# A change to a kernel

A Trainium2 kernel in raw Bass. Each change is traced through the code before it is run; then its result is given, and at the end why.

## The inputs

From the reference program:

~~~python
kernel_name = 'mk_xattn_ffn_d4_seqx_r8_cc85b9'
~~~

The reference program's inputs, by name, type and shape:

~~~text
x: float32 [32, 64, 128]
ctx_1024: float32 [32, 64, 128]
mask_Bx1xSxS2_ik0: int32 [32, 1, 64, 64]
L0_ffn_w1: float32 [512, 128]
L0_ffn_conv_w: float32 [512, 1, 3]
L0_ffn_conv_b: float32 [512]
L0_ffn_w2: float32 [128, 512]
L1_xattn_Wk: float32 [128, 128]
L1_xattn_Wq: float32 [128, 128]
L1_xattn_Wv: float32 [128, 128]
L1_xattn_Wu: float32 [128, 128]
L1_xattn_bu: float32 [128]
L1_ffn_Wg: float32 [128, 8]
L1_ffn_bg: float32 [8]
L1_ffn_W1: float32 [8, 128, 512]
L1_ffn_b1: float32 [8, 512]
L1_ffn_W2: float32 [8, 512, 128]
L1_ffn_b2: float32 [8, 128]
L2_xattn_Wq: float32 [16, 128, 8]
L2_xattn_Wk: float32 [16, 128, 8]
L2_xattn_Wv: float32 [16, 128, 8]
L2_xattn_Wo: float32 [128, 128]
L2_xattn_bo: float32 [128]
L2_ffn_phi: float32 [128, 64, 32]
L2_ffn_W: float32 [64, 128, 128]
L2_ffn_b: float32 [64, 128]
L3_xattn_Wq: float32 [128, 128]
L3_xattn_bq: float32 [128]
L3_xattn_Wk: float32 [128, 128]
L3_xattn_bk: float32 [128]
L3_xattn_Wv: float32 [128, 128]
L3_xattn_bv: float32 [128]
L3_xattn_Wo: float32 [128, 128]
L3_xattn_bo: float32 [128]
L3_ffn_proj_w: float32 [6, 128]
L3_ffn_anchors: float32 [6, 6]
L3_ffn_routing_temp: float32 []
L3_ffn_w1: float32 [6, 128, 64]
L3_ffn_w2: float32 [6, 64, 128]
~~~

## The kernel

This version passes the check below. Parts that the changes do not touch are left out, as marked.

~~~python
from contextlib import ExitStack
import concourse.bass as bass
from concourse import mybir
F32 = mybir.dt.float32
BF16 = mybir.dt.bfloat16
I32 = mybir.dt.int32
ALU = mybir.AluOpType
ACT = mybir.ActivationFunctionType
AX = mybir.AxisListType
B, S, D = 32, 64, 128
N = B * S
T = N // 128
G = 4
TILES = 39
# ... lines 15 to 22 left out
        self.nc, self.name, self.ctx, self.own = nc, name, ExitStack(), []
# ... lines 24 to 38 left out
class Norm:
    def __init__(self, nc, core, st, name, banks, by_quarters=False):
        self.nc, self.core, self.banks, self.by_quarters = nc, core, banks, by_quarters
# ... lines 42 to 54 left out
    def normalise(self, dve, g):
# ... lines 56 to 61 left out
        for t in (4 * g, 4 * g + 1):
            nc.vector.tensor_scalar(xn[:, t, :], x[:, t, :], self.meanvar[:, t, 0:1], self.rstd[:, t:t + 1],
                                    ALU.subtract, ALU.mult).then_inc(self.xn_v, 1)
# ... lines 65 to 67 left out
    def take_v(self, dve, g):
        dve.wait_ge(self.turned_done, g + 1)
        out, own = self.rows(g) if self.by_quarters else (self.core.xnT[:, 512 * g:512 * g + 512], self.banks[g])
# ... lines 71 to 82 left out
    def take_a(self, act, g):
        act.wait_ge(self.turned_done, g + 1)
        out, own = self.rows(g) if self.by_quarters else (self.core.xnT[:, 512 * g:512 * g + 512], self.banks[g])
        self.nc.scalar.activation(out, own, ACT.Copy).then_inc(self.xnT_a, 1)
# ... lines 87 to 93 left out
class Queries:
    def __init__(self, nc, core, st, w, norm, banks, kT, own_values, values, ring):
        self.nc, self.core, self.w, self.norm, self.banks = nc, core, w, norm, banks
# ... lines 97 to 99 left out
    def ask(self, pe, g):
        self.norm.ready(pe, g)
        self.nc.tensor.matmul(self.banks[g], self.w["Wq"][:], self.core.xnT[:, 512 * g:512 * g + 512], start=True, stop=True).then_inc(self.q_made, 1)
# ... lines 103 to 108 left out
    def lay_apart(self, pool):
        nc, T_, DK = self.nc, T, 8
        apart = self.values.rearrange("p (t m b g d) -> p t m b g d", t=T_, m=8, b=2, g=2)
        nc.gpsimd.memset(self.values, 0.0).then_inc(self.zeroed, 1)
        pool.wait_ge(self.zeroed, 1)
        for g in range(2):
            rows = slice(64 * g, 64 * g + 64)
            own = self.own_values[rows].rearrange("p (t b m d) -> p b t m d", b=2, m=8, d=DK)
            for b in range(2):
                nc.gpsimd.tensor_copy(apart[rows, :, :, b, g, :], own[:, b]).then_inc(self.zeroed, 1)
# ... lines 119 to 121 left out
    def lay(self, g, copy):
        apart = self.values.rearrange("p (t m b g d) -> p t m b g d", t=T, m=8, b=2, g=2)
        rows = slice(64 * g, 64 * g + 64)
        own = self.own_values[rows].rearrange("p (t b m d) -> p b t m d", b=2, m=8, d=8)
        for b in range(2):
            copy(apart[rows, :, :, b, g, :], own[:, b]).then_inc(self.zeroed, 1)
    def spread(self, t):
        return spread_heads(self.nc, self.core, self.kT, self.ring[t % 4], t)
def spread_heads(nc, core, kT, out, t):
    own = kT[:, 128 * t:128 * t + 128].unsqueeze(1).broadcast_to([128, 8, 128])
# ... lines 132 to 184 left out
def warp(nc, core):
    ctxT, xnT, R = core.ctxT, core.xnT, 16
    W = S + 1
    costs_dram = nc.dram_tensor("costs", [B, S, S], F32, kind="Internal").ap()
    with Step(nc, "warp") as st:
# ... lines 190 to 225 left out
        core.bit_meanvar = core.gates[:].rearrange("p t e -> p (t e)")[:, 0:2 * T].rearrange("p (t n) -> p t n", n=2)
# ... lines 227 to 244 left out
        quarter = lambda q: slice(32 * q, 32 * q + 32)
        by_head = lambda bank: bank[:].rearrange("p b s -> p (b s)").rearrange("p (q h d) -> p h d q", q=4, h=8)
        by_row = costs_dram.rearrange("(t h) i j -> h i t j", h=2)
        @block.sync
        def _(sp):
# ... lines 250 to 252 left out
            for q in range(4):
                sp.wait_ge(cost_out[q], 32)
                sp.dma_start(mine[quarter(q)], costs_dram[:, R * q:R * q + R, :]).then_inc(cost_in[q], 16)
# ... lines 256 to 260 left out
        def _(pool):
# ... lines 262 to 269 left out
            nc.gpsimd.tensor_tensor(rest[:, 0, :], core.conv_bias[:], core.bias_parts[:], ALU.subtract).then_inc(part_step, 1)
# ... lines 271 to 273 left out
            nc.gpsimd.tensor_tensor(rest[:, 1, :], rest[:, 0, :], parts[:, 0, :], ALU.subtract).then_inc(part_step, 1)
# ... lines 275 to 281 left out
            low, mid = slice(64, 65), slice(32, 33)
# ... lines 283 to 287 left out
            nc.gpsimd.tensor_tensor(core.biases[:], core.biases[:], core.bias16[:], ALU.subtract).then_inc(split_step, 1)
            pool.wait_ge(split_step, 2)
            nc.gpsimd.tensor_copy(core.bias16[mid], core.biases[mid]).then_inc(split_step, 1)
            nc.gpsimd.tensor_copy(core.bias16[low], core.biases[low]).then_inc(split_step, 1)
            pool.wait_ge(split_step, 4)
            nc.gpsimd.tensor_tensor(core.biases[low], core.biases[low], core.bias16[low], ALU.subtract).then_inc(split_step, 1)
            pool.wait_ge(split_step, 5)
            nc.gpsimd.tensor_copy(core.bias16[low], core.biases[low])
        @block.scalar
        def _(act):
            for k in range(2):
                half = slice(1024 * k, 1024 * k + 1024)
                nc.scalar.activation(xsq[:, half], xnT[:, half], ACT.Square).then_inc(xsq_done, 1)
# ... lines 301 to 311 left out
            nc.scalar.activation(cq.rearrange("p q b k -> p b q k"), ctxT[:].rearrange("p (b q k) -> p b q k", q=4, k=16),
                                 ACT.Copy).then_inc(cq_done, 1)
            act.wait_ge(core.loaded["l1"], core.l1["loads"])
            for g in range(G):
                act.wait_ge(part_done, 2 * g + 1)
                nc.scalar.activation(core.l1_asked[:, g, :, 1], by_head(dist_ps[0]), ACT.Copy).then_inc(v_read, 1)
# ... lines 318 to 321 left out
                nc.scalar.activation(by_head_keys[:, g], by_head(dist_ps[1]), ACT.Copy).then_inc(k_read, 1)
            for g in range(G):
                act.wait_ge(keys_turned, g + 1)
                for i in range(2):
                    rows = slice(64 * i, 64 * i + 64)
                    last = nc.scalar.activation(core.l1_values[rows, 8 * g:8 * g + 8, :, i, :],
                                                moved[g % 2][rows].rearrange("p m (b k) -> p b m k", k=16), ACT.Copy)
# ... lines 329 to 338 left out
            nc.scalar.activation(core.biases[:, 2, :], last_bias, ACT.Copy).then_inc(bias_taken, 1)
        @block.tensor
        def _(pe):
            sq = xsq[:].rearrange("p (t h j) -> p t h j", h=2, j=S)
            for k in range(2):
# ... lines 344 to 346 left out
                for t in range(8 * k, 8 * k + 8):
                    for h in range(2):
# ... lines 349 to 351 left out
                        nc.tensor.matmul(o, ctxT[:, tok], xnT[:, tok], start=False, stop=False)
# ... lines 353 to 381 left out
            for n, w in enumerate((core.l3, core.l2)):
                pe.wait_ge(core.loaded[w["name"]], w["loads"])
                of_parity = w["Wv"][:].rearrange("p (m g d) -> p g m d", g=2, d=8)
                for c in range(8):
                    if n or c >= 2:
                        pe.wait_ge(early_taken, 8 * n + c - 1)
                    bank = moved[2 + c % 2][:].rearrange("p k d -> p (k d)")
                    if c < G:
                        last = nc.tensor.matmul(bank, w["Wk"][:], ctxT[:, 512 * c:512 * c + 512], start=True, stop=True)
                    else:
                        for b in range(8):
                            own = ctxT[:, 512 * (c - G) + S * b:512 * (c - G) + S * b + S]
                            for g in range(2):
                                last = nc.tensor.matmul(bank[64 * g:64 * g + 64, 64 * b:64 * b + 64], own, of_parity[:, g], start=True, stop=True)
# ... lines 396 to 421 left out
        def _(dve):
# ... lines 423 to 427 left out
            for k in range(2):
# ... lines 429 to 435 left out
                nc.vector.tensor_tensor(q, q, a, ALU.subtract).then_inc(cost_step, 1)
                dve.wait_ge(cost_step, n + 2)
                nc.vector.scalar_tensor_tensor(r, c, 2.0, r, ALU.subtract, ALU.mult).then_inc(cost_step, 1)
# ... lines 439 to 452 left out
            nc.vector.tensor_scalar(scaled, scaled, ROUND, 1.0, ALU.subtract, ALU.min).then_inc(clipped, 1)
# ... lines 454 to 466 left out
            for i in range(S):
                q, r = divmod(i, R)
                P = quarter(q)
                if r == 0:
                    if q:
                        dve.wait_ge(row_done, i)
                        nc.vector.tensor_copy(table[P, 0, :], table[quarter(q - 1), R, :]).then_inc(border_done, 1)
# ... lines 474 to 495 left out
            nc.vector.tensor_tensor(stops16[:, :, 1:S], running16[:, :, 1:S], running16[:, :, 0:S - 1], ALU.subtract).then_inc(rise_done, 1)
            dve.wait_ge(rise_done, 2)
            for k in range(S):
                q, r = divmod(S - 1 - k, R)
                P = quarter(q)
                if k:
                    dve.wait_ge(exit_done, k)
                if r == R - 1 and q < 3:
                    nc.vector.tensor_copy(entries[P, q, r:r + 1], exits[quarter(q + 1), q + 1, 0:1]).then_inc(carried, 1)
# ... lines 505 to 531 left out
def bit_ffn(nc, core):
    H, C = 512, 4
    x, xn = core.x, core.xn
    with Step(nc, "bit") as st:
# ... lines 536 to 568 left out
        norm = Norm(nc, core, st, "ln2", [bank[:] for bank in up] + [turned[:].rearrange("p b s -> p (b s)")], True)
        asked_done = st.sem("asked_done")
        by_head = lambda bank: bank.rearrange("p (q h d) -> p h d q", q=4, h=8)
# ... lines 572 to 575 left out
        def _(pool):
# ... lines 577 to 579 left out
            for t in range(4, T):
                pool.wait_ge(in_lifted, 5 * (t // 4) + t % 4 + 2)
                nc.gpsimd.tensor_scalar(xs[:, t, :], lifted[:, t, :], ROUND, in_scale[:, t:t + 1], ALU.subtract,
# ... lines 583 to 652 left out
        def _(act):
# ... lines 654 to 658 left out
            def take_in(g):
                act.wait_ge(turned_done, g + 1)
                mine = slice(8 * g, 8 * g + 8)
                nc.scalar.activation(inT[:, 1, mine, :], turned[:], ACT.Copy).then_inc(inT_done, 1)
                nc.scalar.activation(inT[:, 0, mine, 1:S], turned[:, :, 0:S - 1], ACT.Copy).then_inc(inT_done, 1)
                nc.scalar.activation(inT[:, 2, mine, 0:S - 1], turned[:, :, 1:S], ACT.Copy).then_inc(inT_done, 1)
# ... lines 665 to 669 left out
            def take_out(t):
# ... lines 671 to 673 left out
                nc.scalar.activation(wholeT[t % 2][:], wholeT_ps[t % 2][:], ACT.Copy).then_inc(wholeT_taken, 1)
# ... lines 675 to 699 left out
            for g in (0, 2):
                act.wait_ge(asked_done, g + 1)
                nc.scalar.activation(core.l1_asked[:, g, :, 0], by_head(norm.banks[g]), ACT.Copy)
        @block.vector
        def _(dve):
            def normalise(g):
                for t in (4 * g, 4 * g + 1):
                    last = nc.vector.tensor_scalar(xn[:, t, :], x[:, t, :], meanvar[:, t, 0:1], rstd[:, t:t + 1],
                                                   ALU.subtract, ALU.mult)
# ... lines 709 to 724 left out
            def settle(t):
                dve.wait_ge(in_lifted, t + 2)
                nc.vector.tensor_scalar(xs[:, t, :], lifted[:, t, :], ROUND, in_scale[:, t:t + 1], ALU.subtract, ALU.mult).then_inc(xs_done, 1)
# ... lines 728 to 793 left out
def attend(nc, core, name, score, value, output, mix_scale, spread, keys, prepared, next_norm, sets=1, loads=(), read=None,
# ... lines 795 to 798 left out
    with Step(nc, name) as st:
# ... lines 800 to 808 left out
        mix = st.ps("mix", [128, 512])
# ... lines 810 to 817 left out
        both = [bank[:].rearrange("p n s -> p (n s)") for bank in scores]
# ... lines 819 to 826 left out
        def _(pool):
            def spread_keys(t):
                if t >= 4:
                    pool.wait_ge(score_done, t - 3)
                spread(keys[t % 4], t).then_inc(keys_done, 1)
# ... lines 832 to 845 left out
        def _(pe):
# ... lines 847 to 861 left out
            def mix_tile(t):
# ... lines 863 to 866 left out
                for m in range(8):
                    j = m % 4
                    last = nc.tensor.matmul(mix[32 * j:32 * j + 32, 128 * (m // 4):128 * (m // 4) + 128], value(t, m),
                                            probT[t % 2][:, m, :], start=True, stop=True, tile_position=(0, 32 * j))
# ... lines 871 to 896 left out
            for g in range(G):
# ... lines 898 to 902 left out
                if read:
                    norm.ready(pe, g)
                    read(pe, g, mix).then_inc(read_done, 1)
        @block.scalar
        def _(act):
            def take_mix(t):
# ... lines 909 to 911 left out
                nc.scalar.activation(mixedT[t % 2][:].rearrange("p i s -> p (i s)"), mix[:, 0:256], ACT.Copy,
# ... lines 913 to 923 left out
            def take_turned(t, j, ready, done):
# ... lines 925 to 927 left out
                nc.scalar.activation(probT[t % 2][:, 4 * j:4 * j + 4, :], turned[j][:], ACT.Copy).then_inc(done, 1)
# ... lines 929 to 952 left out
            if on_act:
                act.wait_ge(read_done, G)
                on_act(act, mix)
        @block.vector
        def _(dve):
# ... lines 958 to 1017 left out
            if on_dve:
                dve.wait_ge(read_done, G)
                on_dve(dve, mix)
# ... lines 1021 to 1023 left out
def l1_attention(nc, core, loads):
    H = 8
    wu, asked, values = core.l1["Wu"], core.l1_asked, core.l1_values
    normed = (core.xn[:].rearrange("p t d -> p (t d)"), core.xnT[:])
    ring = [normed[p // 2][:, 1024 * (p % 2):1024 * (p % 2) + 1024] for p in range(4)]
    def score(out, own, t):
        own = own.rearrange("p (j h s) -> p h j s", j=2, h=H)
# ... lines 1031 to 1040 left out
    def route_group(pe, g, bank):
        if g == 0:
            pe.wait_ge(core.loaded["gate"], 32)
        for t in range(4 * g, 4 * g + 4):
            last = nc.tensor.matmul(bank[:, 8 * t:8 * t + 128], core.xnT[:, 128 * t:128 * t + 128],
                                    core.Wg[:].unsqueeze(1).broadcast_to([128, 16, 8]), start=True, stop=True)
        return last
    def take_gates(dve, bank):
        nc.vector.tensor_tensor(core.gates[:], bank[:, 0:8 * T].rearrange("p (t e) -> p t e", e=8),
# ... lines 1050 to 1059 left out
def choose_two(nc, st, dve, act_half, done, logits, first, weights, E):
# ... lines 1061 to 1086 left out
    nc.vector.tensor_tensor(share[:, 0], top[:, 0], top[:, 1], ALU.subtract).then_inc(act_half[0], 1)
# ... lines 1088 to 1101 left out
    core.moe_w1, core.moe_w2 = room("w1", [128, E, F]), room("w2", [128, E, C * D])
    core.sums = room("sums", [128, 2, 128], BF16)
    core.count, core.block_no, core.lane, core.spare_row = room("count", [128, 128]), room("block_no", [128, 2 * T]), room("lane", [128, 1]), room("spare_row", [128, TILES])
    core.moe_in = life.enter_context(nc.semaphore("moe_in"))
# ... lines 1106 to 1108 left out
def moe(nc, core):
    E, F, C, M = 8, 512, 4, 2 * T
    a, x, xn, xnT = core.a, core.x, core.xn, core.xnT
# ... lines 1112 to 1114 left out
    with Step(nc, "expert") as st:
# ... lines 1116 to 1135 left out
        given = [xnT[:, 128 * r:128 * r + 128] for r in range(RING)]
# ... lines 1137 to 1144 left out
        gap_done, exp_done, either_done, rank_done = st.sem("gap_done"), st.sem("exp_done"), st.sem("either_done"), st.sem("rank_done")
# ... lines 1146 to 1155 left out
        flat = lambda bank: bank[:].rearrange("p c s -> p (c s)")
        norm = Norm(nc, core, st, "ln4", [up[0][:], up[1][:], flat(turned[0]), flat(turned[1])])
        values, ring = core.l1_keys[:].rearrange("p g j h k q -> p (g j h k q)"), core.l1_values[:].rearrange("p b q i k -> p (b q i k)")
        core.l2_values, core.l2_ring = values, [ring[:, 1024 * n:1024 * n + 1024] for n in range(4)]
        core.l2_queries = queries = Queries(nc, core, st, core.l2, norm, [bank[:] for bank in moved + down], core.early[:, 0:N],
# ... lines 1161 to 1181 left out
        def _(pool):
# ... lines 1183 to 1198 left out
            queries.spread(0).then_inc(first_keys, 1)
# ... lines 1200 to 1297 left out
        def _(act):
            act.wait_ge(gap_done, 1)
            nc.scalar.activation(share[:, 1], share[:, 0], ACT.Exp).then_inc(exp_done, 1)
            act.wait_ge(core.moe_in, 112)
            for q in range(4):
                act.wait_ge(equal_done, q + 1)
                nc.scalar.activation(rows[:, 8 * q:8 * q + 8, 1, :], equals[:, 8 * q:8 * q + 8, :], ACT.Copy,
# ... lines 1305 to 1310 left out
            def take_hidden(i):
# ... lines 1312 to 1314 left out
                nc.scalar.activation(hiddenT[i % 2], turned[i % 2][:], ACT.Copy).then_inc(hiddenT_done, 1)
            def prepare_side(n):
# ... lines 1317 to 1319 left out
                nc.scalar.activation(side(k, t), core.ident[:], ACT.Copy, scale=share[:, 3 - k, t:t + 1]).then_inc(side_done, 1)
# ... lines 1321 to 1329 left out
            queries.lay(0, lambda out, own: nc.scalar.activation(out, own, ACT.Copy))
# ... lines 1331 to 1344 left out
        def _(dve):
# ... lines 1346 to 1365 left out
            nc.vector.tensor_tensor(share[:, 0], top[:, 1], top[:, 0], ALU.subtract).then_inc(gap_done, 1)
# ... lines 1367 to 1371 left out
            done(nc.vector.tensor_tensor(starts[:], ends[:], tiles[:], ALU.subtract))
# ... lines 1373 to 1394 left out
            high, low = row_ps[:, 0:TILES], row_ps[:, TILES:2 * TILES]
            done(nc.vector.tensor_scalar(second[:], high, 128.0, None, ALU.mult))
            done(nc.vector.tensor_tensor(held[:], second[:], low, ALU.add))
# ... lines 1398 to 1487 left out
def l3_attention(nc, core):
    E = 6
    def code_group(pe, g, bank):
        if g == 0:
            pe.wait_ge(core.loaded["code"], core.code_loads)
        for t in range(4 * g, 4 * g + 4):
            last = nc.tensor.matmul(bank[:, E * t:E * t + 20 * E], core.xnT[:, 128 * t:128 * t + 128],
                                    core.code_w[:].unsqueeze(1).broadcast_to([128, 20, E]), start=True, stop=True)
        return last
    def take_codes(act, bank):
        nc.scalar.activation(core.code[:], bank[:, 0:T * E].rearrange("p (t e) -> p t e", e=E), ACT.Tanh, scale=1.0 / 0.3)
    head_attention(nc, core, "l3", core.l3, False, core.l3_queries, "ln7", read=code_group, on_act=take_codes)
def soft_moe(nc, core):
    a = core.a
    I, SC, P4 = 8, 256, 4
    with Step(nc, "soft") as st:
# ... lines 1504 to 1506 left out
        spread = [core.l3_ring[:].rearrange("p (t s) -> p t s", t=T), st.sb("spread1", [128, T, SC])]
        comb = core.l3_values[:].rearrange("p (t s) -> p t s", t=T)
        combT = st.sb("combT", [128, 2, T, 128])
# ... lines 1510 to 1512 left out
        low = st.sb("low", [128, 2, SC])
# ... lines 1514 to 1517 left out
        outs = [st.sb(f"outs{n}", [128, 2, 2, 2, D]) for n in range(3)]
        acc = st.sb("acc", [128, T, D])
        own = st.sb("own", [128, I, T])
        neg = st.sb("neg", [128, I, T])
        gap = st.sb("gap", [128, I, T])
# ... lines 1523 to 1525 left out
        slot_ps = [st.ps(f"slot_ps{h}", [128, 2, SC]) for h in range(2)]
        turn_ps = [st.ps(f"turn_ps{n}", [128, 2, 2, 128]) for n in range(2)]
        expert_ps = [st.ps(f"expert_ps{c}", [128, 2, 2, D]) for c in range(2)]
        mix_ps = st.ps("mix_ps", [128, 4, D])
        swap_ps = st.ps("swap_ps", [128, 2, SC])
        W_in = [st.sem(f"W_in{p}") for p in range(2)]
        logit_done, logit_taken = st.sem("logit_done"), st.sem("logit_taken")
        high_step, tall_done, tall_swapped, peak_done = (st.sem("high_step"), st.sem("tall_done"), st.sem("tall_swapped"),
                                                         st.sem("peak_done"))
        own_done, neg_done, gap_done, scale_done = st.sem("own_done"), st.sem("neg_done"), st.sem("gap_done"), st.sem("scale_done")
# ... lines 1536 to 1538 left out
        turn_done, turn_taken = st.sem("turn_done"), st.sem("turn_taken")
        slot_done, slot_taken = st.sem("slot_done"), st.sem("slot_taken")
        expert_done, expert_taken = st.sem("expert_done"), st.sem("expert_taken")
        mix_done, added = st.sem("mix_done"), st.sem("added")
        token_step, put_done = st.sem("token_step"), st.sem("put_done")
        flat = lambda bank: bank[:].rearrange("p a b -> p (a b)")
        flat4 = lambda bank: bank[:].rearrange("p a b s -> p (a b s)")
        norm = Norm(nc, core, st, "ln6", [flat4(turn_ps[0]), flat4(turn_ps[1]), flat(slot_ps[0]), flat(slot_ps[1])])
        kept = core.l1_asked[:].rearrange("p g h j k q -> p (g h j k q)")
        core.l3_queries = queries = Queries(nc, core, st, core.l3, norm, [flat(swap_ps), flat4(expert_ps[0]), flat4(expert_ps[1]), flat(mix_ps)],
                                            kept[:, 0:N], kept[:, N:2 * N], core.l3_values[:], [core.l3_ring[:, 1024 * n:1024 * n + 1024] for n in range(4)])
# ... lines 1550 to 1555 stand in the diff
                if i >= 2:
                    sp.wait_ge(expert_done, 16 * (i - 1))
                    sp.wait_ge(expert_taken, 16 * (i - 1))
                for c in range(2):
                    sp.dma_start(W[i % 2][:, 4 * c:4 * c + 4, :], a["soft_W"][2 * i + c]).then_inc(W_in[i % 2], 16)
                    sp.dma_start(bias[i % 2][:, c, :], a["soft_b_rows"][2 * i + c]).then_inc(W_in[i % 2], 16)
# ... lines 1562 to 1578 stand in the diff
                pe.wait_ge(tall_done, j + 1)
                if j:
                    pe.wait_ge(peak_done, j)
                nc.tensor.matmul(swap_ps[:, 0, :], core.halves[:], tall[:], start=True, stop=True).then_inc(tall_swapped, 1)
            def swap_part(j):
                pe.wait_ge(part_done, j + 1)
                if j:
                    pe.wait_ge(total_done, j)
                nc.tensor.matmul(swap_ps[:, 1, :], core.halves[:], part[:], start=True, stop=True).then_inc(part_swapped, 1)
            def turn(i, k):
# ... lines 1589 to 1591 left out
                for c in range(2):
                    for tt in range(2):
                        last = nc.tensor.transpose(turn_ps[k % 2][:, c, tt, :], comb[:, 2 * k + tt, 128 * c:128 * c + 128],
                                                   core.ident[:])
                last.then_inc(turn_done, 1)
            def fill_slots(i, g):
                u = 8 * i + g
                pe.wait_ge(share_done, 4 * i + g // 2 + 1)
                if g:
                    pe.wait_ge(slot_taken, u)
                else:
                    pe.wait_ge(logit_taken, min(8 * i + 16, 8 * I))
                    if 1 <= i < I - 1:
                        pe.wait_ge(high_step, 7 * i + 14)
                for tt in range(2):
                    t = 2 * g + tt
                    for h in range(2):
                        rows = slice(64 * h, 64 * h + 64)
                        last = nc.tensor.matmul(slot_ps[h][:, tt, :], core.xn[rows, t, :], spread[i % 2][rows, t, :],
                                                start=True, stop=True)
                last.then_inc(slot_done, 1)
            def experts(i, g, c):
# ... lines 1614 to 1616 left out
                pe.wait_ge(slot_taken, u + 1)
                if u:
                    pe.wait_ge(expert_taken, 2 * u - 1 + c)
                for h in range(2):
                    for tt in range(2):
                        for j in range(4):
                            last = nc.tensor.matmul(expert_ps[c][32 * j:32 * j + 32, h, tt, :],
                                                    slots[u % 3][:, h, tt, 128 * c + 32 * j:128 * c + 32 * j + 32],
                                                    W[i % 2][:, 4 * c + j, :], start=True, stop=True, tile_position=(0, 32 * j))
                last.then_inc(expert_done, 1)
            def mix(i, g):
                u = 8 * i + g
                pe.wait_ge(expert_taken, 2 * u + 2)
                pe.wait_ge(turn_taken, 8 * i + g + 1)
                if u:
# ... lines 1632 to 1641 stand in the diff
            for k in range(8):
                logits(0, k)
            logits(1, 0)
            logits(1, 1)
            swap_tall(0)
            for k in range(2, 8):
                logits(1, k)
            turn(0, 0)
            turn(0, 1)
            swap_part(0)
            for k in range(2, 7):
                turn(0, k)
            for i in range(I):
                ahead = i + 1 < I
                if i:
                    experts(i - 1, 7, 0)
                    experts(i - 1, 7, 1)
                    mix(i - 1, 6)
                    swap_part(i)
                if i and ahead:
# ... lines 1662 to 1682 stand in the diff
            norm.turn(pe, 0)
            mix(I - 1, 7)
            norm.turn(pe, 1)
            queries.ask(pe, 0)
            norm.turn(pe, 2)
            pe.wait_ge(expert_taken, 16 * I)
            queries.ask(pe, 1)
            norm.turn(pe, 3)
            queries.ask(pe, 2)
            pe.wait_ge(added, 8 * I)
            queries.ask(pe, 3)
        @block.scalar
        def _(act):
            def take_logits(j, k):
                act.wait_ge(logit_done, 8 * j + k + 1)
                if j >= 2 and k == 0:
                    act.wait_ge(slot_done, 8 * (j - 1))
                nc.scalar.activation(spread[j % 2][:, 2 * k:2 * k + 2, :], slot_ps[k % 2][:], ACT.Copy).then_inc(logit_taken, 1)
            def take_turned(i, k):
                act.wait_ge(turn_done, 8 * i + k + 1)
                nc.scalar.activation(combT[:, :, 2 * k:2 * k + 2, :], turn_ps[k % 2][:], ACT.Copy).then_inc(turn_taken, 1)
            def take_slots(i, g):
                u = 8 * i + g
                act.wait_ge(slot_done, u + 1)
                if u >= 3:
                    act.wait_ge(expert_done, 2 * u - 4)
                for h in range(2):
                    last = nc.scalar.activation(slots[u % 3][:, h], slot_ps[h][:], ACT.Copy)
                last.then_inc(slot_taken, 1)
# ... lines 1712 to 1726 stand in the diff
                nc.scalar.activation(spread[j % 2][:, quarter(k), :], spread[j % 2][:, quarter(k), :], ACT.Exp).then_inc(exp_done, 1)
            for k in range(8):
                take_logits(0, k)
            exp_comb(0, 0)
            exp_comb(0, 1)
            take_logits(1, 0)
            take_logits(1, 1)
            exp_comb(0, 2)
            exp_spread(0, 0)
            exp_comb(0, 3)
            exp_spread(0, 1)
            take_logits(1, 2)
            take_logits(1, 3)
            exp_spread(0, 2)
            exp_spread(0, 3)
            for k in range(4, 8):
                take_logits(1, k)
            for i in range(I):
                ahead = i + 1 < I
                if i and ahead:
                    take_logits(i + 1, 0)
                    take_logits(i + 1, 1)
                for k in range(7):
                    if i and ahead and k + 2 < 8:
                        take_logits(i + 1, k + 2)
                    take_turned(i, k)
                for g in range(8):
                    take_slots(i, g)
                    if g == 0:
                        take_turned(i, 7)
                    if ahead:
# ... lines 1758 to 1767 stand in the diff
                    elif g == 6:
                        norm.shift_rows(act, 0)
            norm.deviate(act, 1)
            norm.shift_rows(act, 1)
            norm.take_a(act, 0)
            norm.deviate(act, 2)
            norm.shift_rows(act, 2)
            norm.take_a(act, 1)
            norm.deviate(act, 3)
# ... lines 1777 to 1780 left out
        def _(pool):
            def lower(j, k):
                pool.wait_ge(peak_done, j + 1)
                pool.wait_ge(comb_done, 4 * j + k + 1)
                nc.gpsimd.tensor_tensor(spread[j % 2][:, quarter(k), :], spread[j % 2][:, quarter(k), :], wide(peak),
                                        ALU.subtract).then_inc(low_done, 1)
            def share(j, k):
                pool.wait_ge(inv_done, j + 1)
                nc.gpsimd.tensor_tensor(spread[j % 2][:, quarter(k), :], spread[j % 2][:, quarter(k), :], wide(inv),
# ... lines 1790 to 1804 left out
            pool.wait_ge(turn_done, 8 * I)
            queries.lay_apart(pool)
            for t in range(4):
                queries.spread(t)
        @block.vector
        def _(dve):
            def heighten(j, k, own):
                if k == 1:
                    if j:
                        dve.wait_ge(tall_done, j)
                    nc.vector.tensor_tensor(high[:], spread[j % 2][:, 0:2, :], own, ALU.max).then_inc(high_step, 1)
                elif k:
                    dve.wait_ge(high_step, 7 * j + k - 1)
                    nc.vector.tensor_tensor(high[:], high[:], own, ALU.max).then_inc(high_step, 1)
# ... lines 1819 to 1834 stand in the diff
                    dve.wait_ge(neg_done, j + 1)
                    nc.vector.tensor_tensor(gap[:, j, :], neg[:, j, :], neg[:, j - 1, :], ALU.subtract).then_inc(gap_done, 1)
                else:
                    nc.vector.tensor_copy(neg[:, 0, :], own[:, 0, :]).then_inc(neg_done, 1)
            def take_peak(j):
                dve.wait_ge(tall_swapped, j + 1)
                if j:
                    dve.wait_ge(low_done, 4 * j)
                nc.vector.tensor_tensor(peak[:], tall[:], swap_ps[:, 0, :], ALU.max).then_inc(peak_done, 1)
            def lower_first(k):
                dve.wait_ge(peak_done, 1)
                dve.wait_ge(comb_done, k + 1)
                nc.vector.tensor_tensor(spread[0][:, quarter(k), :], spread[0][:, quarter(k), :], wide(peak),
                                        ALU.subtract).then_inc(low_done, 1)
            def share_first():
                dve.wait_ge(inv_done, 1)
                nc.vector.tensor_tensor(spread[0][:, quarter(0), :], spread[0][:, quarter(0), :], wide(inv),
                                        ALU.mult).then_inc(share_done, 1)
            def add_up(j, k):
                dve.wait_ge(exp_done, 4 * j + k + 1)
                for m in range(2):
                    here = spread[j % 2][:, 4 * k + 2 * m:4 * k + 2 * m + 2, :]
# ... lines 1857 to 1860 left out
                    elif k == 0:
                        nc.vector.tensor_tensor(low[:], dve_first[-1], here, ALU.add).then_inc(sum_step, 1)
                    else:
                        dve.wait_ge(sum_step, 7 * j + 2 * k + m - 1)
                        nc.vector.tensor_tensor(low[:], low[:], here, ALU.add).then_inc(sum_step, 1)
                if k == 3:
# ... lines 1867 to 1869 left out
                    nc.vector.tensor_tensor(part[:], low[:, 0, :], low[:, 1, :], ALU.add).then_inc(part_done, 1)
# ... lines 1871 to 1877 left out
            def take_experts(i, g, c):
# ... lines 1879 to 1882 left out
                nc.vector.tensor_tensor(outs[u % 3][:, c].rearrange("p h t d -> p (h t) d"),
                                        expert_ps[c][:].rearrange("p h t d -> p (h t) d"),
                                        bias[i % 2][:, c, :].unsqueeze(1).broadcast_to([128, 4, D]),
                                        ALU.add).then_inc(expert_taken, 1)
            def add(i, g):
                u = 8 * i + g
                dve.wait_ge(mix_done, u + 1)
                if i == 0:
                    nc.vector.tensor_copy(acc[:, 2 * g:2 * g + 2, :], mix_ps[:, 0:2, :]).then_inc(added, 1)
                else:
# ... lines 1893 to 1895 left out
                    for tt in range(2):
                        t = 2 * g + tt
                        last = nc.vector.scalar_tensor_tensor(acc[:, t, :], acc[:, t, :], scale[:, i, t:t + 1],
                                                              mix_ps[:, tt, :], ALU.mult, ALU.add)
# ... lines 1900 to 1922 left out
            for k in range(8):
                survey(0, k)
            conclude(0)
            take_peak(0)
            lower_first(0)
            lower_first(1)
            survey(1, 0)
            lower_first(2)
            add_up(0, 0)
            survey(1, 1)
            lower_first(3)
            add_up(0, 1)
            survey(1, 2)
            add_up(0, 2)
            survey(1, 3)
            add_up(0, 3)
            invert(0)
            share_first()
            survey(1, 4)
            survey(1, 5)
            for i in range(I):
                ahead = i + 1 < I
                if i:
                    take_experts(i - 1, 7, 0)
                    take_experts(i - 1, 7, 1)
# ... lines 1948 to 1967 stand in the diff
                    take_experts(i, g - 1, 1)
                    if i == 0 and g == 1:
                        conclude(1)
                    if g >= 2:
                        add(i, g - 2)
                    if not ahead and g >= 3:
                        put(g - 3)
                    if not ahead and g in (4, 6):
                        survey_rows(range(2 * g - 8, 2 * g - 4))
# ... lines 1977 to 1982 stand in the diff
                if i == 0:
                    add_up(1, 3)
            take_experts(I - 1, 7, 0)
            take_experts(I - 1, 7, 1)
            survey_rows(range(8, 10))
            add(I - 1, 6)
            put(5)
            survey_rows(range(10, 12))
            norm.variances(dve, 2)
# ... lines 1992 to 2002 left out
def code_moe(nc, core):
    E, HID, K, P, AHEAD = 6, 64, 6, 3, 12
    x, xnT = core.x, core.xnT
    there = lambda t: 0 <= t < T
    with Step(nc, "codex") as st:
        code, dot, logits = core.code, st.sb("dot", [128, T, E]), st.sb("logits", [128, T, E])
        both = st.sb("both", [128, T, E, K])
# ... lines 2010 to 2016 left out
        gap_done, half_done, route_done = st.sem("gap_done"), st.sem("half_done"), st.sem("route_done")
# ... lines 2018 to 2030 left out
        def _(pe):
            def raise_tile(t):
                if t >= 4:
                    pe.wait_ge(hidden_done, t - 3)
                nc.tensor.matmul(up[t % 4][:, 0:E * HID], xnT[:, 128 * t:128 * t + 128], core.code_w1[:], start=True, stop=True).then_inc(up_done, 1)
# ... lines 2036 to 2058 left out
        def _(dve):
# ... lines 2060 to 2069 left out
            nc.vector.tensor_scalar(logits[:], dot[:], 6.0, half[:, 0:1], ALU.subtract, ALU.mult).then_inc(step, 1)
            dve.wait_ge(step, 6)
            first = core.first6[:].unsqueeze(1).broadcast_to([128, T, E])
            share.append(choose_two(nc, st, dve, (gap_done, half_done), route_done, logits, first, core.code_route[:], E))
# ... lines 2074 to 2087 left out
        def _(act):
# ... lines 2089 to 2091 left out
            def take(t):
# ... lines 2093 to 2095 left out
                nc.scalar.activation(hiddenT[t % 2][:], turned[t % 2][:, 0:P, :], ACT.Copy).then_inc(hiddenT_done, 1)
            for t in range(6):
                bend(t)
            act.wait_ge(gap_done, 1)
# ... lines 2100 to 2105 left out
def prepare(nc, core, sb, load):
    a = core.a
    core.columns, core.batch_of = sb("columns", [128, S]), sb("batch_of", [128, 2, T])
    load("ways", core.columns[:], a["columns"])
    load("ways", core.batch_of[:], a["batch_of"])
    core.bit_mean = sb("bit_mean", [128, 2])
    core.tap_w = sb("tap_w", [128, 3, 512])
    core.bit_w2 = sb("bit_w2", [128, 512], BF16)
    core.bias_parts = sb("bias_parts", [65, 512], BF16)
    core.ones16 = sb("ones16", [65, 128], BF16)
    core.bias16 = sb("bias16", [65, 3, D], BF16)
    core.Wg, core.bg = sb("Wg", [128, 8]), sb("bg", [128, 8])
    core.first8, core.gates = sb("first8", [128, 8]), sb("gates", [128, T, 8])
# ... lines 2119 to 2140 left out
    core.head_of = sb("head_of", [128, 8])
    load("head_of", core.head_of[:], a["head_of"])
    core.mask = sb("mask", [128, T, S], I32)
    core.mask_bias = sb("mask_bias", [128, T * S], BF16)
# ... lines 2145 to 2149 left out
    core.parity, core.tile_of = sb("parity", [128, 2]), sb("tile_of", [128, 4])
    load("l1", core.parity[:], a["parity"])
    load("l1", core.tile_of[:], a["tile_of"])
    core.l1_xq = core.xnT[:].rearrange("p (q b k) -> p q b k", q=4, k=16)
    core.code_loads = 16 * 6
    core.code_w, core.code_temp = sb("code_w", [128, 6]), sb("code_temp", [128, 1])
    core.code_w1, core.code_w2 = sb("code_w1", [128, 384]), sb("code_w2", [128, 3, D])
    core.anchors, core.first6 = sb("anchors", [128, 6, 6]), sb("first6", [128, 6])
    core.code_route, core.code = sb("code_route", [128, T, 6]), sb("code", [128, T, 6])
# ... lines 2159 to 2162 left out
    core.halves = sb("halves", [128, 128])
    core.phi = sb("phi", [128, 16, 128])
    load("halves", core.halves[:], a["halves"])
    load("phi", core.phi[:], a["soft_phi"].rearrange("c d s -> d c s"))
def layout(v):
# ... lines 2168 to 2203 left out
    for key in ("l2", "l3"):
        apart = np.zeros((4, 2, 2, 8, 2, 2, D), np.float32)
        heads = np.asarray(out[f"{key}_Wo"]).reshape(2, 4, 2, 8, D)
        for b in range(2):
            apart[:, b, :, :, b, :, :] = heads.transpose(1, 2, 3, 0, 4)
        out[f"{key}_Wo_apart"] = apart.reshape(128, 2, 2, D)
# ... lines 2210 to 2215 left out
    pair, quarter = np.arange(4)[:, None, None], np.arange(4)[:, None]
# ... lines 2217 to 2237 left out
def build(nc, a):
    core = Core()
    with ExitStack() as life:
        def sb(name, shape, dt=F32):
            return life.enter_context(nc.sbuf_tensor(name, shape, dt))
        core.x = sb("x_tok", [128, T, D])
        core.xflat = core.x[:].rearrange("p t d -> p (t d)")
        core.xn = sb("xn_tok", [128, T, D])
        core.xnT = sb("xnT", [128, N])
        core.ctxT = sb("ctxT", [128, N])
        core.ident = sb("ident", [128, 128])
        core.ones = sb("ones", [128, 128])
        core.eps = sb("eps", [128, 1])
        core.gathered = [life.enter_context(nc.semaphore(f"gathered{r}")) for r in range(8)]
        core.scattered = [life.enter_context(nc.semaphore(f"scattered{r}")) for r in range(8)]
        core.a = a
        core.loaded = {}
# ... lines 2255 to 2263 left out
        core.ident16 = sb("ident16", [128, 128], BF16)
        loads.append((core.ident16[:], a["ident16"], core.loaded["consts"]))
        core.zero = sb("zero", [128, 1])
        loads.append((core.zero[:], a["zero"], core.loaded["consts"]))
        core.consts_count = 80
        load("ctxT", core.ctxT[:], a["ctxT"])
        prepare(nc, core, sb, load)
        core.kept_life, core.l1_life = ExitStack(), ExitStack()
        core.l1_asked = core.kept_life.enter_context(nc.sbuf_tensor("l1_asked", [128, G, 8, 2, 16, 4], F32))
        core.kept_in = life.enter_context(nc.semaphore("kept_in"))
        core.kept_dram = nc.dram_tensor("kept", [128, 2 * N], F32, kind="Internal").ap()
        core.early = core.l1_life.enter_context(nc.sbuf_tensor("early", [128, 2 * N], F32))
        core.l1_keys = core.l1_life.enter_context(nc.sbuf_tensor("l1_keys", [128, G, 2, 8, 16, 4], F32))
        core.l1_values = core.l1_life.enter_context(nc.sbuf_tensor("l1_values", [128, B, 4, 2, 16], F32))
        early = sum(sem in [core.loaded[n] for n in ("x", "consts", "ctxT", "ways")] for dst, src, sem in loads)
        core.first_loads, core.late = loads[:early], loads[early:]
# ... lines 2280 to 2297 left out
        Step.ended.extend(core.loaded[n].num for n in ("ctx", "bit", "taps", "bias", "biases"))
# ... lines 2299 to 2325 left out
~~~

## The check

Each version is built for the chip and then run in the instruction-level simulator with its race detector on. The run must end, and the outputs must be finite and agree with the reference within bounds. A version can fail by a data race, a semaphore race, a deadlock, NaN or inf, wrong values, a read of memory that it has not written, or a refusal by the build. The simulator fills memory that was never written with NaN and refuses most reads of bytes that still belong to an earlier tile.

## Change 1, to the kernel above

~~~diff
--- before.py
+++ after.py
@@ -1550,6 +1550,10 @@
         block = st.block()
         quarter = lambda k: slice(4 * k, 4 * k + 4)
         wide = lambda v: v[:].unsqueeze(1).broadcast_to([128, 4, SC])
+        apart = [bank[:].rearrange("p h t d -> p h (t d)") for bank in expert_ps]
+        logit_bank = lambda j, k: apart[k % 2] if j >= 2 and k % 4 >= 2 else slot_ps[k % 2][:]
+        neg_by = lambda j, k: j + 1 if j < 2 else 4 * (j - 2) + k + 3
+        gap_by = lambda j: j if j < 2 else 4 * (j - 1) + 1
         @block.sync
         def _(sp):
             for i in range(I):
@@ -1562,17 +1566,22 @@
         @block.tensor
         def _(pe):
             def logits(j, k):
-                if k >= 2:
+                if j >= 2:
+                    if k >= 4:
+                        pe.wait_ge(logit_taken, 8 * j + k - 3)
+                        if k >= 5:
+                            pe.wait_ge(high_step, 7 * j + k - 4)
+                    elif k >= 2:
+                        pe.wait_ge(expert_taken, 16 * (j - 2) + 15 + k - 2)
+                    else:
+                        pe.wait_ge(slot_taken, 8 * (j - 1))
+                elif k >= 2:
                     pe.wait_ge(logit_taken, 8 * j + k - 1)
-                    if j >= 2 and k >= 3:
-                        pe.wait_ge(high_step, 7 * j + k - 2)
-                elif j >= 2:
-                    pe.wait_ge(slot_taken, 8 * (j - 1))
                 elif j == 1:
                     pe.wait_ge(logit_taken, 8)
                 for tt in range(2):
                     t = 2 * k + tt
-                    last = nc.tensor.matmul(slot_ps[k % 2][:, tt, :], core.xnT[:, 128 * t:128 * t + 128],
+                    last = nc.tensor.matmul(logit_bank(j, k)[:, tt, :], core.xnT[:, 128 * t:128 * t + 128],
                                             phi[:, 2 * j:2 * j + 2, :], start=True, stop=True)
                 last.then_inc(logit_done, 1)
             def swap_tall(j):
@@ -1632,10 +1641,10 @@
                     pe.wait_ge(added, u)
                 for tt in range(2):
                     for c in range(2):
-                        for h in range(2):
-                            last = nc.tensor.matmul(mix_ps[64 * h:64 * h + 64, tt, :],
-                                                    combT[:, c, 2 * g + tt, 64 * h:64 * h + 64], outs[u % 3][:, c, h, tt, :],
-                                                    start=(c == 0), stop=(c == 1))
+                        for j in range(4):
+                            last = nc.tensor.matmul(mix_ps[32 * j:32 * j + 32, tt, :],
+                                                    combT[:, c, 2 * g + tt, 32 * j:32 * j + 32], outs[u % 3][:, c, j // 2, tt, :],
+                                                    start=(c == 0), stop=(c == 1), tile_position=(0, 32 * j))
                 last.then_inc(mix_done, 1)
             pe.wait_ge(core.loaded["phi"], 16)
             pe.wait_ge(core.loaded["halves"], 16)
@@ -1662,21 +1671,24 @@
                     logits(i + 1, 0)
                     logits(i + 1, 1)
                 if i:
-                    mix(i - 1, 7)
                     for k in range(7):
                         if ahead and k + 2 < 8:
                             logits(i + 1, k + 2)
                         turn(i, k)
                 fill_slots(i, 0)
+                if i:
+                    mix(i - 1, 7)
                 turn(i, 7)
+                if i and ahead:
+                    swap_tall(i + 1)
                 for g in range(1, 8):
+                    fill_slots(i, g)
                     experts(i, g - 1, 0)
-                    if g == (1 if i else 2) and ahead:
-                        swap_tall(i + 1)
-                    fill_slots(i, g)
                     experts(i, g - 1, 1)
                     if g >= 2:
                         mix(i, g - 2)
+                    if g == 2 and not i:
+                        swap_tall(1)
             experts(I - 1, 7, 0)
             experts(I - 1, 7, 1)
             mix(I - 1, 6)
@@ -1712,15 +1724,16 @@
             def exp_comb(j, k):
                 if j == 0:
                     act.wait_ge(own_done, 2 * k + 2)
-                elif k == 0:
-                    act.wait_ge(neg_done, j + 1)
-                    act.wait_ge(turn_done, 8 * j)
+                else:
+                    act.wait_ge(neg_done, neg_by(j, k))
+                    if k == 0:
+                        act.wait_ge(turn_done, 8 * j)
                 for t in range(4 * k, 4 * k + 4):
                     last = nc.scalar.activation(comb[:, t, :], spread[j % 2][:, t, :], ACT.Exp, bias=(neg if j else own)[:, j, t:t + 1],
                                                 accum_out=sums[:, j, t:t + 1])
                 last.then_inc(comb_done, 1)
             def exp_gap(j):
-                act.wait_ge(gap_done, j)
+                act.wait_ge(gap_done, gap_by(j))
                 nc.scalar.activation(scale[:, j, :], gap[:, j, :], ACT.Exp).then_inc(scale_done, 1)
             def exp_spread(j, k):
                 act.wait_ge(low_done, 4 * j + k + 1)
@@ -1758,10 +1771,11 @@
                         h = g if i else g - 1
                         if 0 <= h < 4:
                             exp_comb(i + 1, h)
-                        if h == 0:
+                        if h == (4 if i else 0):
                             exp_gap(i + 1)
-                        if 2 <= h < 6:
-                            exp_spread(i + 1, h - 2)
+                        low = h - 3 if i else h - 2
+                        if 0 <= low < 4:
+                            exp_spread(i + 1, low)
                     elif g == 5:
                         norm.begin()
                         norm.deviate(act, 0)
@@ -1819,16 +1833,26 @@
             def survey(j, k):
                 here = spread[j % 2][:, 2 * k:2 * k + 2, :]
                 dve.wait_ge(logit_taken, 8 * j + k + 1)
-                if j >= 2:
-                    heighten(j, k, slot_ps[k % 2][:])
                 nc.vector.tensor_reduce(own[:, j, 2 * k:2 * k + 2], here, AX.X, ALU.max, negate=True).then_inc(own_done, 1)
                 if j < 2:
                     heighten(j, k, here)
-            def conclude(j):
+            def survey_slots(j, k):
+                dve.wait_ge(logit_taken, 8 * j + k + 1)
+                heighten(j, k, logit_bank(j, k))
+            def survey_tokens(j, k):
+                survey(j, 2 * k)
+                survey(j, 2 * k + 1)
+                dve.wait_ge(own_done, 8 * j + 2 * k + 2)
+                nc.vector.tensor_tensor(neg[:, j, quarter(k)], neg[:, j - 1, quarter(k)], own[:, j, quarter(k)], ALU.min).then_inc(neg_done, 1)
+                dve.wait_ge(neg_done, neg_by(j, k))
+                nc.vector.tensor_tensor(gap[:, j, quarter(k)], neg[:, j, quarter(k)], neg[:, j - 1, quarter(k)], ALU.subtract).then_inc(gap_done, 1)
+            def heighten_last(j):
                 dve.wait_ge(high_step, 7 * j + 7)
                 if j:
                     dve.wait_ge(tall_swapped, j)
                 nc.vector.tensor_tensor(tall[:], high[:, 0, :], high[:, 1, :], ALU.max).then_inc(tall_done, 1)
+            def conclude(j):
+                heighten_last(j)
                 dve.wait_ge(own_done, 8 * j + 8)
                 if j:
                     nc.vector.tensor_tensor(neg[:, j, :], neg[:, j - 1, :], own[:, j, :], ALU.min).then_inc(neg_done, 1)
@@ -1948,20 +1972,20 @@
                     add(i - 1, 6)
                     invert(i)
                 if i and ahead:
-                    survey(i + 1, 0)
-                    survey(i + 1, 1)
+                    for k in range(8):
+                        survey_slots(i + 1, k)
+                    heighten_last(i + 1)
                 if i:
                     add(i - 1, 7)
                 if i and ahead:
-                    for k in range(2, 8):
-                        survey(i + 1, k)
-                    conclude(i + 1)
+                    survey_tokens(i + 1, 0)
+                    take_peak(i + 1)
                 if not ahead:
                     invert_tokens()
                 for g in range(1, 8):
                     take_experts(i, g - 1, 0)
-                    if g == (1 if i else 2) and ahead:
-                        take_peak(i + 1)
+                    if g == 2 and not i:
+                        take_peak(1)
                     if i == 0 and g == 1:
                         survey(1, 6)
                         survey(1, 7)
@@ -1977,6 +2001,8 @@
                         norm.variances(dve, g // 2 - 2)
                     if not ahead and g in (5, 7):
                         norm.normalise(dve, g // 2 - 2)
+                    if i and ahead and g < 4:
+                        survey_tokens(i + 1, g)
                     h = g if i else g - 1
                     if ahead and h >= 4:
                         add_up(i + 1, h - 4)
~~~

### Trace

1. The hunks, in order.
 - Setup: `apart` views `expert_ps[c]` as [128, 2, 256]. `logit_bank(j, k)` picks `apart[k % 2]` for j >= 2 and k in {2, 3, 6, 7}, otherwise `slot_ps[k % 2]`. `neg_by` and `gap_by` give semaphore counts.
 - `logits`: new waits, and output to `logit_bank(j, k)`.
 - `mix`: four 32-column tiles in place of two of 64.
 - PE main loop: `mix(i - 1, 7)`, `swap_tall` and `fill_slots` move.
 - ACT `exp_comb` and `exp_gap`: counts from `neg_by` and `gap_by`.
 - ACT main loop: `exp_gap` at h = 4 and `exp_spread` one step later, for i > 0.
 - DVE: for j >= 2 the work of `survey` and `conclude` split into `survey_slots`, `survey_tokens` and `heighten_last`.
 - DVE main loop: calls re-placed, `take_peak` earlier, `survey_tokens` at g < 4.

2. Shapes of the new view. `expert_ps[c]` is [128, 2, 2, 128] fp32, which is 2 KiB, one bank. "p h (t d)" gives [128, 2, 256]; each logits matmul writes 256 columns at `[:, tt, :]`. SC is 256, so it fits.

3. Are the logits writes into `expert_ps` ordered against the experts? For k = 2, j = i + 1, the wait is `expert_taken >= 16 * (j - 2) + 15`. With i = 1, j = 2 that is 15. `take_experts(0, 7, 0)` is the 2·7+1 = 15th, and k = 3 waits for 16. Both old readers are finished. k = 6 waits for `logit_taken >= 8j + 3` and `high_step >= 7j + 2`. `heighten` increments once for each k from 1 to 7, so 7j + 2 is the k = 2 read by DVE. That closes the DVE reader of `apart[0]`; k = 7 with 7j + 3 is alike.

4. Does every reader of the logits follow them to the new bank? DVE does: `heighten(j, k, logit_bank(j, k))`. The ACT reader is `take_logits`: `nc.scalar.activation(spread[j % 2][:, 2 * k:2 * k + 2, :], slot_ps[k % 2][:], ACT.Copy)`. It stands outside every hunk; the ACT hunk begins below `take_slots`. For j = 2 and k = 2, PE writes `expert_ps[0]` and ACT copies `slot_ps[0]`, which holds k = 0 or whatever came after. So `spread[0][:, 4:6, :]` receives the wrong tile's logits. The same holds for k = 3, 6 and 7, for every j from 2 to 7.

5. Is that misdirected read ordered against the next writer of `slot_ps[0]`? That writer is `logits(2, 4)`.
 - PE at i = 1 issues logits k = 0, 1, then k = 2, turn 0, k = 3, turn 1, k = 4.
 - `logits(2, 4)` waits for `logit_taken >= 8 * 2 + 4 - 3` = 17, met by `take_logits(2, 0)`; there is no `high_step` wait, since k = 5 is the first with one.
 - `take_logits(2, 2)` waits for `logit_done >= 19`, the completion of `logits(2, 2)`, and raises `logit_taken` to 19.
 - Nothing printed makes PE see 19 before k = 4. Could turn 0 or turn 1 supply it? Their opening wait lines are left out. ACT's first `take_turned(1, 0)` comes after `take_logits(2, 2)`, and `turn_ps` has two banks, so turn 2 is the first to need that take; turn 2 is issued after `logits(2, 4)`.

 So the ACT read of `slot_ps[0]` and the PE write of it have no order.

6. The odd bank: `logits(2, 5)` writes `slot_ps[1]` after `logit_taken >= 18` and `high_step >= 15`. `take_logits(2, 3)` reads `slot_ps[1]` and makes `logit_taken` 20. `high_step` 15 is `heighten(2, 1)`, which needs `logit_taken` 18 only. Before k = 5 stands turn 2, which may wait for the take of turn 0, but ACT issues `take_logits(2, 3)` after `take_turned(1, 0)`. Unordered again. DVE's `survey_slots(2, 1)` also reads `slot_ps[1]` once `logit_taken` is 18, free to overlap `take_logits(2, 3)`. The Trainium skill's PSUM page states that two engines on one bank and quadrant collide, reads against reads included.

7. The `mix` change: output rows 32j, stationary columns 32j, tile position (0, 32j), source h = `j // 2`. Rows 0-63 take h = 0 and 64-127 take h = 1, as before. Each 32-row quadrant gets start at c = 0 and then c = 1. With tt outer, tt = 1's start clears bits of tt = 0 only after tt = 0 is complete. The clearing rule is the skill's zero region of bank × quadrants, so the sums survive.

8. Could the moves deadlock? `mix(i - 1, 7)` now follows `fill_slots(i, 0)`, which needs `high_step >= 7i + 14`, all of `survey_slots(i + 1, ·)`. DVE runs those before `add(i - 1, 7)`, the consumer of that mix. `swap_tall(i + 1)` needs `tall_done` i + 2, from `heighten_last`, also before that add. `take_peak` comes after the add and `survey_tokens`, and PE's swap needs nothing from it beyond peak i. `fill_slots(i, g)` ahead of `experts(i, g - 1, 0)` needs `slot_taken` u. `take_slots(u)` needs `expert_done` 2u − 4, experts already issued. No cycle shows.

9. `combT` under the moved mix: tiles 14 and 15 are rewritten by `take_turned(i, 7)`, which needs turn(i, 7), issued after the mix. `matmul`s complete in program order by the TensorE page, so turn's completion implies that mix has read.

10. Counts: after j = 0 and 1, `neg_done` is 2 and `gap_done` 1. `survey_tokens(2, 0)` makes 3, and `neg_by(2, 0)` = 3. `neg_by(2, 3)` = 6, and `neg_by(3, 0)` = 7. `gap_by(2)` = 5 = 1 + 4. They agree.

11. Weighing: the stale `slot_ps[k % 2]` in `take_logits` does two things. It feeds wrong logits from j = 2 on, and it leaves the read of `slot_ps[0]` unordered with `logits(j, 4)`, with `slot_ps[1]` alike. The missing order holds on every schedule and is met at j = 2, long before any output is compared. The race detector is expected to report it first; wrong values are the fallback if the detector needs a real overlap in time.

Verdict before the run: it fails with a data race (chance of passing: 3 in 100).

### Result

The version failed with a data race.

~~~text
PsumBankConflict: PSUM bank conflict (core 0): Activation READ(soft_slot_ps0) and the earlier PE WRITE(soft_slot_ps0) both use PSUM bank 0, partitions 0-31, and nothing orders them: the earlier instruction is PE instruction #2660 and engine Activation is only synchronized with PE instructions through #2648.
Prior Instruction I-9386 :  PE Matmult out=[dt.float32@soft_slot_ps0_set+256:[[512, 128], [1, 256]]] in=[dt.float32@phi_set+512:[[2048, 128], [1, 256]], dt.float32@xnT_set+1152:[[2048, 128], [1, 128]]] start_tensor_calc=True stop_tensor_calc=True tile_size=(128, 128) tile_position=(0, 0)  update:S[soft_logit_done]++1
Current Instruction I-13528 : ACT Activation wait:S[soft_logit_done]>=19 out=[dt.float32@l3_ring_set+1024:[[4096, 128], [1, 512]]] in=[dt.float32@soft_slot_ps0_set:[[512, 128], [1, 512]], 0, 1, 0] func=ActivationFunctionType.Copy  update:S[soft_logit_taken]++1
~~~

## Trying a fix

Steps 4 and 5 found it: the waiter on `soft_logit_done` >= 19 is `take_logits(2, 2)`, and the PE write at `phi` 512, `xnT` 1152 is `logits(2, 4)`, tt = 1. ACT must read `logit_bank(j, k)`; extra PE waits would leave wrong values.

~~~diff
--- before.py
+++ after.py
@@ -1710,5 +1710,5 @@
                 if j >= 2 and k == 0:
                     act.wait_ge(slot_done, 8 * (j - 1))
-                nc.scalar.activation(spread[j % 2][:, 2 * k:2 * k + 2, :], slot_ps[k % 2][:], ACT.Copy).then_inc(logit_taken, 1)
+                nc.scalar.activation(spread[j % 2][:, 2 * k:2 * k + 2, :], logit_bank(j, k), ACT.Copy).then_inc(logit_taken, 1)
             def take_turned(i, k):
                 act.wait_ge(turn_done, 8 * i + k + 1)
~~~

With ACT on the right bank, `logits(2, 4)` needs only take 17, and `logits(j, 6)` and `logits(j, 7)` wait for the ACT take and DVE read of their `expert_ps` bank. `fill_slots(i, 0)` waits for all takes and `high_step` before the next experts. The main risk is a second fault in the moved calls, whose left-out waits in `turn` and `take_experts` cannot be checked; the printed counts agree, so a pass is likely. Chance of passing: 88 in 100.

The patched version passed the check.

The run confirms that with ACT reading `logit_bank(j, k)` the order and the values hold in the simulator; the patched version was not run on a chip. The patch cures the fault, adds no wait and gives up no part of the change. The other printed logits reader, `survey_slots`, already names the new bank. The moved calls and the new `mix` tiles passed together; no run tested them alone.

## Why change 1 failed

The rule comes from the message: two engines that use one PSUM bank on the same partitions need an order between them. The count 8j + 1 in the new `logits(j, 4)` supplies that order only if every reader has left `slot_ps[0]` for k = 2.

Before the change the same copy line was safe. There `logits(j, 4)` waited for 8j + 3, which is exactly `take_logits(j, 2)`.

A chip would be harmed. The copy takes the wrong bank's logits whatever the timing, and the Trainium skill's PSUM page says that a TensorE write overlapping a ScalarE read of one bank and quadrant raises `PSUM_COLLISION`.

The trace in hindsight. The trace's verdict was right. Steps 4 and 5 decide the case and hold. Step 5 leaned on left-out opening waits of `turn`; the message settles that doubt, since it calls the PE write the earlier of the two and says "nothing orders them". The message does not name the odd-bank race of step 6, and the patched line removes it too: `logit_bank(2, 3)` is `apart[1]`. The wrong values of steps 4 and 11 were not seen, since the race stopped the run first. Step 3 tested the logits against the earlier expert readers but not against the later experts that overwrite the same banks; for those, the printed waits of `fill_slots(i, 0)` on `logit_taken` and `high_step` stand first on PE.

To carry over. When a change moves a matmul's output to another PSUM bank, whether or not it loosens the reuse waits to suit, check that every reader, on ACT as well as DVE, names the new bank, including readers in lines the change leaves alone.
